# A change to a kernel

A Trainium2 kernel in raw Bass. Each change is traced through the code before it is run; then its result is given, and at the end why.

## The inputs

From the reference program:

~~~python
kernel_name = 'mk_conv_attn_hybrid_d4_conv_nhwc96_4543e3'
~~~

The reference program's inputs, by name, type and shape:

~~~text
x: float32 [4, 64, 64, 96]
L0_conv_in_proj_w: float32 [384, 96]
L0_conv_conv_w: float32 [192, 1, 3, 3]
L0_conv_conv_b: float32 [192]
L0_conv_x_proj_w: float32 [4, 38, 192]
L0_conv_dt_w: float32 [4, 192, 6]
L0_conv_dt_b: float32 [4, 192]
L0_conv_A_logs: float32 [768, 16]
L0_conv_Ds: float32 [768]
L0_conv_ln_w: float32 [192]
L0_conv_ln_b: float32 [192]
L0_conv_out_proj_w: float32 [96, 192]
L1_conv_in_proj_w: float32 [384, 96]
L1_conv_conv_w: float32 [192, 1, 3, 3]
L1_conv_conv_b: float32 [192]
L1_conv_x_proj_weight: float32 [4, 38, 192]
L1_conv_dt_projs_weight: float32 [4, 192, 6]
L1_conv_dt_projs_bias: float32 [4, 192]
L1_conv_A_logs: float32 [768, 16]
L1_conv_Ds: float32 [768]
L1_conv_ln_gamma: float32 [192]
L1_conv_ln_beta: float32 [192]
L1_conv_out_proj_w: float32 [96, 192]
L2_attn_Wqkv: float32 [96, 288]
L2_attn_bqkv: float32 [288]
L2_attn_Wff: float32 [96, 96]
L2_attn_bff: float32 [96]
L2_ffn_W1: float32 [384, 96]
L2_ffn_b1: float32 [384]
L2_ffn_W2: float32 [96, 384]
L2_ffn_b2: float32 [96]
L3_attn_Wqkv: float32 [96, 288]
L3_attn_bqkv: float32 [288]
L3_attn_Wff: float32 [96, 96]
L3_attn_bff: float32 [96]
L3_ffn_W1: float32 [384, 96]
L3_ffn_b1: float32 [384]
L3_ffn_W2: float32 [96, 384]
L3_ffn_b2: float32 [96]
~~~

## The kernel

This version passes the check below. Parts that the changes do not touch are left out, as marked.

~~~python
from contextlib import ExitStack
import concourse.bass as bass
from concourse import mybir
ALU = mybir.AluOpType
ACT = mybir.ActivationFunctionType
F32 = mybir.dt.float32
BF16 = mybir.dt.bfloat16
F16 = mybir.dt.float16
F8 = mybir.dt.float8e5
CH = 96
SIDE = 64
L = SIDE * SIDE
PAD = SIDE + 2
D = 2 * CH
NS = 16
RANK = 6
K = 4
TAPS = 9
HID = 4 * CH
HT = HID // 128
T = 1024
B = 512
NCH = L // T
STEPS = K * NCH
DB = 32
NQ = NS // 4
NG = 3
GT = 2 * NQ
NT = NG * GT
NP = NT // 2
TAIL = NCH - 1
RS, RH, RD, RP = 2, 3, 3, 4
C8 = L // B
ROWS = B // SIDE
XD = CH
XROWS = CH + RANK
YB, SLOT, PB, SB = 0, 1, 5, 6
# ... lines 38 to 44 stand in the diff
def windows(order):
    out = [[("pre", 0)]]
    for s in range(len(order) + 1):
        p, r = divmod(s, 4)
# ... lines 49 to 56 left out
        attn = [("attn", n) for n in layers]
        post = [("post", s - 1)] if s else []
# ... lines 59 to 78 stand in the diff
        self.saves, self.outs, self.loads = n["saves"], n["outs"], n["loads"]
        self.loaded, self.saved = loaded, saved
def jobs_of(order, plan):
    flat = [job for jobs in plan for job in jobs]
    done = {"pre": 0, "post": 0, "attn": 0, "saves": 0, "outs": 0, "loads": 0}
    out, held = {}, None
    for i, (kind, n) in enumerate(flat):
        follows = flat[i + 1] if i + 1 < len(flat) else None
        loaded = saved = False
        if kind == "pre":
            b, l = order[n]
            loaded = l == 0 or held != b
# ... lines 91 to 96 stand in the diff
            b, l = divmod(n, 2)
            loaded = held != b
            saved = l == 0 and follows != ("attn", n + 1)
# ... lines 100 to 143 left out
SUMS = (1, 3, 0, 2, K)
SUM_AT = (0, 2, 4, 8, 10)
# ... lines 146 to 151 stand in the diff
    nb = a["x"].shape[0]
    order = scan_order(nb)
    plan = windows(order)
    NSC = len(order)
    W = NSC * STEPS
# ... lines 157 to 161 left out
    x_d = dram("x_d", [nb, CH, L])
    t_d = dram("t_d", [nb, 2, CH, L])
    bc_d = dram("bc_d", [2, 2 * NS, T])
    ctx = ExitStack()
    with ctx:
        def sb(name, shape, dt=F32):
            return ctx.enter_context(nc.sbuf_tensor(name, shape, dt))
        def sem(name):
            return ctx.enter_context(nc.semaphore(name))
        def after(e, s, n):
            if n > 0:
# ... lines 173 to 181 stand in the diff
        dec = sb("dec", [128, RD, T])
        hs = sb("hs", [128, RH, T])
        pr = sb("pr", [128, RP, T])
        crep = sb("crep", [128, NQ, T])
# ... lines 186 to 192 stand in the diff
        wz = sb("wz", [CH, 2, D])
        cb = sb("cb", [CH, 2, 2])
        xp = sb("xp", [CH, 2, 2, K, XROWS])
# ... lines 196 to 227 left out
        g2 = sb("g2", [CH, 1])
        rstd = sb("rstd", [CH, 1])
# ... lines 230 to 247 stand in the diff
        selb_f = durf[0:CH, 384:896].rearrange("p (q n) -> p q n", q=NQ)
        neg_f = durf[0:CH, 896:1088].rearrange("p (v n) -> p v n", v=2)
        w1_f = durf[0:CH, 1088:1856].rearrange("p (l n) -> p l n", l=2)
        w2_f = durf[:, 1856:2432].rearrange("p (l m n) -> p l m n", l=2, m=HT)
# ... lines 252 to 255 left out
        ps = ctx.enter_context(nc.psum_tensor("ps", [128, 8, B], F32))
# ... lines 257 to 259 left out
        def lane(c, overlapped):
            return lanes[0 if overlapped else c % LANES]
        def through(m, c, overlapped):
# ... lines 263 to 275 stand in the diff
            return v.rearrange("p (r w) -> p r w", w=SIDE)
        w_in = sem("w_in")
# ... lines 278 to 280 left out
        xd_p, xd_a = sem("xd_p"), sem("xd_a")
        s_a, sub_p = sem("s_a"), sem("sub_p")
        z_p, z_a = sem("z_p"), sem("z_a")
        sp_a = sem("sp_a")
        du_g = sem("du_g")
        c_out = sem("c_out")
# ... lines 287 to 299 left out
        x_in = sem("x_in")
        st_v = sem("st_v")
        gn_v, gn_p, gn_a = sem("gn_v"), sem("gn_p"), sem("gn_a")
        nz_a = sem("nz_a")
        cu_p = sem("cu_p")
# ... lines 305 to 315 stand in the diff
        x_out = sem("x_out")
        ac_p, as_a, av_p, ar_a, at_v = sem("ac_p"), sem("as_a"), sem("av_p"), sem("ar_a"), sem("at_v")
# ... lines 318 to 324 left out
        o_out = sem("o_out")
        after_wait_p, after_wait_v, after_wait_a = sem("after_wait_p"), sem("after_wait_v"), sem("after_wait_a")
        before = jobs_of(order, plan)
# ... lines 328 to 352 left out
        def landed(m, c, one, of_lane, size, overlapped):
            return (one, size * (m + 1)) if overlapped else (of_lane[c % LANES], size * (c // LANES + 1))
# ... lines 355 to 359 left out
        def _(sp):
# ... lines 361 to 392 left out
            def load_x(done, src):
                after(sp, cu_p, C8 * UNITS * done.pre)
                after(sp, x_out, 16 * done.saves)
                after(sp, o_out, 16 * done.outs)
                sp.wait_ge(set_g, 1)
                sp.dma_start(xb[:, 1:1 + SIDE, 1:1 + SIDE], rows(src)).then_inc(x_in, 16)
# ... lines 399 to 411 left out
                            sp.dma_start(z_d[j].rearrange("(h p) t -> p h t", h=2)[:, :, cols], cst[:, 1]).then_inc(uz_out, 16)
                    yield
# ... lines 414 to 426 stand in the diff
                    if k == K:
                        src, dst = u_d[j][ch, B * c:B * (c + 1)], buf[:, h, :]
                    elif l == 0 and k % 2 == 1:
                        src = y_d[j, k][ch, :].rearrange("p (w r) -> p w r", r=SIDE)[:, :, ROWS * c:ROWS * (c + 1)]
                        dst = buf[:, h, :].rearrange("p (w r) -> p w r", r=ROWS)
                    else:
                        src, dst = y_d[j, k][ch, B * c:B * (c + 1)], buf[:, h, :]
                    sp.dma_start(dst, src).then_inc(arrived, 16)
            def post(j, overlapped):
                b, l = order[j]
                done = before["post", j]
                sp.wait_ge(y_out, 32 * NG * STEPS * (j + 1))
                after(sp, uz_out, 32 * C8 * done.pre)
                after(sp, fy_a, C8 * done.attn)
# ... lines 441 to 465 stand in the diff
                            arrived, _ = landed(m, c, zq_in, zqt_in, 32, overlapped)
                            for h in range(2):
                                sp.dma_start(lane(c, overlapped).zq[:, h, :], z_d[j][CH * h:CH * (h + 1), B * c:B * (c + 1)]).then_inc(arrived, 16)
                        if s == 38 and done.saved:
                            sp.wait_ge(px_v, m + 1)
                            sp.dma_start(rows(x_d[b])[:, ROWS * c:ROWS * (c + 1), :], chunk(c)).then_inc(x_out, 16)
                    yield
            def attn(N, overlapped):
# ... lines 474 to 480 left out
                for tick in range(a1_ticks(overlapped)):
                    for c in range(C8):
                        if overlapped and tick - a1_every(overlapped) * c == 6:
                            sp.wait_ge(at_v, M + c + 1)
                            sp.dma_start(t_d[b, l][:, B * c:B * (c + 1)], tnl[c % 2][0:CH, :]).then_inc(t_out[c % 2], 16)
# ... lines 486 to 491 left out
                for tick in range(A2_TICKS):
                    if overlapped and tick < C8:
                        after(sp, ao_p, M + tick - 1)
                        sp.wait_ge(kv_p, 2 * (M + C8))
                        sp.dma_start(tnl[tick % 2][0:CH, :], t_d[b, l][:, B * tick:B * (tick + 1)]).then_inc(t_in[tick % 2], 16)
                    yield
                for tick in range(ff_ticks(overlapped)):
                    for c in range(C8):
                        if tick - ff_every(overlapped) * c == 17 and (l == 1 or done.saved):
                            sp.wait_ge(fx_g, M + c + 1)
                            to, landed = (out[b], o_out) if l else (x_d[b], x_out)
                            sp.dma_start(rows(to)[:, ROWS * c:ROWS * (c + 1), :], chunk(c)).then_inc(landed, 16)
                    yield
            stages = {"pre": pre, "post": post, "attn": attn}
            def load_u(w):
                s, k, c = w // STEPS, w % STEPS // NCH, w % NCH
                l = order[s][1]
                need = 2 * (c + 1) if k == 0 else C8
                for h in range(2):
                    after(sp, ga_a, 2 * (w - 1) + h + 1)
                    sp.wait_ge(uz_out, 32 * (C8 * s + need))
                    ch = slice(CH * h, CH * (h + 1))
                    t0 = image_block(l, k, c, T)
                    if l == 0 and k % 2 == 1:
                        src = rows(u_d[s][ch, :])[:, :, t0 // SIDE:(t0 + T) // SIDE]
                        dst = ust[:, h, :].rearrange("p (h w) -> p h w", h=SIDE)
# ... lines 518 to 533 stand in the diff
                after(sp, exp_a, GT * (G - 1))
                after(sp, scan_v, GT * (G - 1))
                for j in range(2):
# ... lines 537 to 539 left out
                    sp.dma_start(dtr[:, 2 * (G % 2) + j, :], src.unsqueeze(1).to_broadcast([DB, 4, T])).then_inc(dt_in[G % 2], 16)
                for j in range(2):
                    h, jj = divmod(2 * g + j, NG)
                    sp.wait_ge(du_g, 2 * w + h + 1)
                    src = us[DB * jj:DB * (jj + 1), half(h, w), :]
                    sp.dma_start(dur[:, 2 * (G % 2) + j, :], src.unsqueeze(1).to_broadcast([DB, 4, T])).then_inc(du_in[G % 2], 16)
            def store_y(g, w):
# ... lines 547 to 549 left out
                for hf in range(2):
                    t0 = image_block(order[s][1], k, 2 * c + hf, B)
                    sp.dma_start(y_d[s, k][2 * DB * g:2 * DB * (g + 1), t0:t0 + B],
# ... lines 553 to 562 stand in the diff
                if w % STEPS == STEPS - 1:
                    run(side)
                for i in range(NT):
                    if i == 0:
                        load_group(1, w)
# ... lines 568 to 574 stand in the diff
                    if i == 4 and w:
                        store_y(2, w - 1)
                    if i == 8:
                        load_group(2, w)
                    if i == 12:
                        store_y(0, w)
# ... lines 581 to 588 stand in the diff
                            load_c((i - 19) // 2, w + 1)
                    next(side, None)
# ... lines 591 to 593 left out
            sp.wait_ge(o_out, 16 * C8 * nb)
        @block.tensor
        def _(pe):
# ... lines 597 to 602 left out
            def pre(j, overlapped):
# ... lines 604 to 608 left out
                for tick in range(PRE_GN):
                    if tick == 6:
                        pe.wait_ge(gn_v, 4 * done.pre + 1)
                        pe.matmul(ps[0:CH, SB, 0:1], grp[:, :], mv[:, 0:1], start=True, stop=True).then_inc(gn_p, 1)
                    if tick == 8:
                        pe.wait_ge(gn_v, 4 * done.pre + 3)
                        pe.matmul(ps[0:CH, SB + 1, 0:1], grp[:, :], g2[:, :], start=True, stop=True).then_inc(gn_p, 1)
# ... lines 616 to 639 left out
            def post(j, overlapped):
# ... lines 641 to 643 left out
                if not overlapped:
                    pe.wait_ge(scan_v, W * NT)
                for tick in range(post_ticks(overlapped)):
                    for c in range(C8):
                        s = tick - post_every(overlapped) * c
                        m = C8 * done.post + c
# ... lines 650 to 657 stand in the diff
                            for h in range(2):
                                v = buf[:, h, :]
# ... lines 660 to 663 left out
                            mm.then_inc(sm_p, 1)
                        if s == 15:
                            if overlapped:
                                pe.wait_ge(ys_a, m + 1)
                            else:
                                pe.wait_ge(yt_v, c + 1)
# ... lines 670 to 679 left out
                        if s == 35:
                            pe.wait_ge(pg_g, m + 1)
# ... lines 682 to 685 left out
            def attn(N, overlapped):
# ... lines 687 to 747 left out
                for tick in range(ff_ticks(overlapped)):
                    for c in range(C8):
# ... lines 750 to 759 left out
                        if s in (6, 7, 8):
# ... lines 761 to 763 left out
                            if r == 2:
                                pe.wait_ge(f1_a, HT * m + 1)
# ... lines 766 to 768 left out
                        if s == 12:
                            pe.wait_ge(fc_a, m + 1)
                            pe.wait_ge(f1_a, HT * m + 2)
# ... lines 772 to 778 left out
            def x_dbl(hf, w):
                s, k = w // STEPS, w % STEPS // NCH
                l = order[s][1]
                pe.wait_ge(ga_a, 2 * w + 2)
                after(pe, z_a, 4 * w + 2 * hf)
                for h in range(2):
                    mm = pe.matmul(ps[0:XROWS, PB, :], xp[:, l, h, k, :], us[:, half(h, w), B * hf:B * (hf + 1)],
                                   start=(h == 0), stop=(h == 1))
                mm.then_inc(xd_p, 1)
            def residue(r, hf, w):
                pe.wait_ge(s_a, 6 * w + 3 * hf + r + 1)
                pe.matmul(ps[0:CH, PB, :], neg[:, r, :], sbc[:, w % 2, B * hf:B * (hf + 1)],
                          start=False, stop=True, skip_group_check=True).then_inc(sub_p, 1)
            def steps(h, hf, w):
                s, k = w // STEPS, w % STEPS // NCH
                if h == 0:
                    pe.wait_ge(s_a, 6 * w + 3 * hf + 3)
# ... lines 796 to 802 stand in the diff
                if i == 0:
                    pe.wait_ge(s_a, 6 * w + 6)
# ... lines 805 to 809 left out
            def reduce2(m):
# ... lines 811 to 815 left out
                for hf in range(2):
                    for j in range(2):
                        strip = 2 * hf + j
# ... lines 819 to 824 stand in the diff
                    residue(0, hf, w)
                    residue(1, hf, w)
                    steps(0, hf, w)
                    steps(1, hf, w)
# ... lines 829 to 834 stand in the diff
                if w % STEPS == STEPS - 1:
                    run(side)
                for i in range(NT):
                    n = w * NT + i
                    if n + 1 < W * NT and not on_pool(n + 1):
                        fill(n + 1)
# ... lines 841 to 854 stand in the diff
            run(beside(plan[NSC + 1], stages, False))
        @block.scalar
        def _(act):
# ... lines 858 to 861 left out
            def pre(j, overlapped):
                b, l = order[j]
                done = before["pre", j]
                N = done.pre
                for _ in range(x_lead(done, overlapped)):
                    yield
                for tick in range(PRE_GN):
                    if tick == 9:
                        act.wait_ge(gn_p, 2 * N + 2)
                        act.activation(rstd[:, :], ps[0:CH, SB + 1, 0:1], ACT.Ln, bias=eps[:, :]).then_inc(gn_a, 1)
                        act.wait_ge(gn_a, 2 * N + 1)
                        act.activation(rstd[:, :], rstd[:, :], ACT.Exp, scale=-0.5).then_inc(gn_a, 1)
                    if 11 <= tick < 15:
                        act.wait_ge(gn_v, 4 * N + 4)
                        if l == 1:
                            act.wait_ge(x_out, 16 * done.saves)
                        for c in (2 * (tick - 11), 2 * (tick - 11) + 1):
                            act.activation(chunk(c), chunk(c), ACT.Identity, scale=rstd[:, :], bias=nbias[:, :]).then_inc(nz_a, 1)
                    yield
                for tick in range(conv_ticks(overlapped)):
                    for c in range(C8):
                        n = C8 * N + c
                        for v in range(UNITS):
                            if tick == unit_tick(c, v, overlapped) + 1:
# ... lines 886 to 891 left out
                                else:
                                    act.activation(cst[:, 1, v // 2, :], ps[0:CH, SB, :], ACT.Identity).then_inc(ev_a, 1)
# ... lines 894 to 900 left out
            def post(j, overlapped):
                b, l = order[j]
                N = before["post", j].post
# ... lines 904 to 929 left out
            def attn(N, overlapped):
# ... lines 931 to 935 left out
                for tick in range(a1_ticks(overlapped)):
                    for c in range(C8):
# ... lines 938 to 950 left out
                        if s in (7, 8):
# ... lines 952 to 954 left out
                            act.activation(v.kvs[:, 2 * r:2 * r + 2, :], ps[:, v.bank + r, 0:2 * D].rearrange("p (t n) -> p t n", n=D),
                                           ACT.Identity).then_inc(kv_a, 1)
# ... lines 957 to 959 left out
                for tick in range(ff_ticks(overlapped)):
                    for c in range(C8):
# ... lines 962 to 974 left out
                        if s in (7, 8, 9):
                            r = s - 7
                            act.wait_ge(f1_p, HT * m + r + 1)
                            act.activation(v.h16[:, r, :], ps[:, v.bank + r % 2, :], ACT.Identity).then_inc(f1_a, 1)
                        if s == 10:
                            for r in range(HT):
                                act.wait_ge(f1_a, HT * m + r + 1)
                                act.activation(v.h16[:, r, :], v.h16[:, r, :], ACT.Relu, bias=b1q[:, l, r:r + 1]).then_inc(fh_a, 1)
                            act.wait_ge(fh_a, HT * (m + 1))
                            after(act, f2_p, through(m, c, overlapped))
                            act.sem_inc(after_wait_a, 1)
                            act.activation(v.hq, v.h16, ACT.Identity, saturate=False).then_inc(fc_a, 1)
                        if s == 13:
                            act.wait_ge(f2_p, m + 1)
                            after(act, fx_g, through(m, c, overlapped))
                            act.activation(v.y16, ps[0:CH, v.bank + 1, :], ACT.Identity).then_inc(fy_a, 1)
                            act.wait_ge(fy_a, m + 1)
                            act.activation(v.y16, v.y16, ACT.Identity, bias=b2q[:, l:l + 1]).then_inc(fb_a, 1)
                    yield
            stages = {"pre": pre, "post": post, "attn": attn}
# ... lines 995 to 1001 stand in the diff
                    ins = act.activation(dst, src, ACT.Identity)
# ... lines 1003 to 1011 stand in the diff
                else:
                    after(act, fill_p, others(NT * (w - 1)))
# ... lines 1014 to 1023 stand in the diff
                act.sem_inc(after_wait_a, 1)
                act.preload_act_table(ACT.Softplus)
                act.wait_ge(z_a, 4 * w + 4)
                for h in range(2):
                    v = de[:, half(h, w), :]
                    act.activation(v, v, ACT.Softplus, bias=dtb[:, order[s][1], k, h:h + 1]).then_inc(sp_a, 1)
                act.preload_act_table_set("natural_log_exp_and_others")
            def decay(n):
                w, i = divmod(n, NT)
                s, k = w // STEPS, w % STEPS // NCH
                G = n // GT
                if i % GT == 0:
                    act.wait_ge(dt_in[G % 2], 32 * (G // 2 + 1))
# ... lines 1037 to 1043 left out
                act.activation(to, dtr[:, 2 * (G % 2) + i % 2, :], ACT.Exp,
                               scale=ac[:, order[s][1], k, i:i + 1]).then_inc(exp_a, 1)
            def keep(n):
                w, i = divmod(n, NT)
                if w % NCH < TAIL:
                    act.wait_ge(scan_v, n + 1)
                    act.activation(carry[:, i:i + 1], hs[:, n % RH, T - 1:T], ACT.Identity).then_inc(carry_a, 1)
            def collect(E):
                w, g = divmod(E, NG)
                s, k = w // STEPS, w % STEPS // NCH
                act.wait_ge(red_p, NP * w + NQ * (g + 1))
                after(act, y_out, 32 * E)
# ... lines 1056 to 1061 stand in the diff
                for hf in range(2):
                    states_in(hf, w)
                    for r in range(3):
                        split(r, hf, w)
                    keep_z(0, hf, w)
                    keep_z(1, hf, w)
# ... lines 1068 to 1073 stand in the diff
                if w % STEPS == 0:
                    side = beside(plan[w // STEPS + 1], stages, True)
                if w % STEPS == STEPS - 1:
                    run(side)
                for i in range(NT):
# ... lines 1079 to 1085 left out
                    if i == 3 and w:
                        collect(NG * w - 1)
# ... lines 1088 to 1105 stand in the diff
        @block.vector
        def _(dve):
# ... lines 1108 to 1117 left out
            dve.tensor_tensor(dsum[:, :, :], ds_k[:, :, 0, :], ds_k[:, :, 1, :], ALU.add).then_inc(set_v, 1)
            for k in range(2, K):
                dve.wait_ge(set_v, k - 1)
                dve.tensor_tensor(dsum[:, :, :], dsum[:, :, :], ds_k[:, :, k, :], ALU.add).then_inc(set_v, 1)
# ... lines 1122 to 1131 left out
            dve.memset(sd[CH:CH + 1, 2048:3072], 1.0).then_inc(set_v, 1)
            def pre(j, overlapped):
                b, l = order[j]
                done = before["pre", j]
                N = done.pre
                for _ in range(x_lead(done, overlapped)):
                    yield
                for tick in range(PRE_GN):
                    if 1 <= tick < 5:
                        if done.loaded:
                            dve.wait_ge(x_in, 16 * (done.loads + 1))
                        else:
                            dve.wait_ge(px_v, C8 * done.post)
# ... lines 1145 to 1151 left out
                    if tick == 7:
                        dve.wait_ge(gn_p, 2 * N + 1)
                        dve.wait_ge(gn_v, 4 * N + 1)
                        dve.tensor_tensor(gd[:, :], mv[:, 0:1], ps[0:CH, SB, 0:1], ALU.subtract).then_inc(gn_v, 1)
                        dve.wait_ge(gn_v, 4 * N + 2)
                        dve.scalar_tensor_tensor(g2[:, :], gd[:, :], gd[:, 0:1], mv[:, 1:2], ALU.mult, ALU.add).then_inc(gn_v, 1)
# ... lines 1158 to 1164 left out
            def post(j, overlapped):
                N = before["post", j].post
                for tick in range(post_ticks(overlapped)):
                    for c in range(C8):
                        s = tick - post_every(overlapped) * c
                        m = C8 * N + c
                        v = lane(c, overlapped)
# ... lines 1172 to 1178 stand in the diff
                            dve.tensor_tensor(buf[2], buf[2], buf[3], ALU.add).then_inc(ya_v, 1)
                            dve.wait_ge(ya_v, 3 * c + 2)
# ... lines 1181 to 1186 left out
                            dve.tensor_tensor(v.ys, buf[0], buf[4], ALU.add).then_inc(yt_v, 1)
                        if s == 24:
                            dve.wait_ge(pr_a, 2 * m + 2)
                            dve.wait_ge(xc_a, m + 1)
                            for h in range(2):
                                ins = dve.tensor_tensor(v.ys[:, h, :], v.ys[:, h, :], ps[0:CH, v.bank, :], ALU.mult)
# ... lines 1193 to 1200 stand in the diff
                done = before["attn", N]
                M = C8 * N
                for _ in range(x_lead(done, overlapped)):
                    yield
                if not overlapped and l == 0:
                    dve.wait_ge(exp_a, W * NT)
                    dve.memset(dtr[CH:CH + 1, :, :], 1.0)
                for tick in range(a1_ticks(overlapped)):
                    for c in range(C8):
# ... lines 1210 to 1219 left out
                        if s == 11:
                            dve.wait_ge(am_p, m + 1)
                            if c == 0:
                                after(dve, mid_v, 3 * N)
                                dve.tensor_copy(macc, ps[0:CH, v.bank + 1, 0:CH]).then_inc(am_v, 1)
                            else:
                                dve.wait_ge(am_v, m)
                                dve.tensor_tensor(macc, macc, ps[0:CH, v.bank + 1, 0:CH], ALU.add).then_inc(am_v, 1)
                    yield
                dve.wait_ge(am_v, M + C8)
                dve.tensor_tensor(tbd, macc, mask[:, :], ALU.mult).then_inc(mid_v, 1)
                yield
                dve.wait_ge(mid_p, 2 * N + 1)
                dve.tensor_copy(mm_, ps[0:CH, SB, 0:CH]).then_inc(mid_v, 1)
                yield
                dve.wait_ge(mid_p, 2 * N + 2)
                dve.tensor_copy(pp, ps[0:CH + 1, SB + 1, 0:CH]).then_inc(mid_v, 1)
# ... lines 1237 to 1257 left out
            def inp(n):
                i, G = n % NT, n // GT
# ... lines 1260 to 1263 left out
            def states(n):
# ... lines 1265 to 1269 left out
                if on_pool(n):
                    G = n // GT
# ... lines 1272 to 1292 left out
        def _(pool):
# ... lines 1294 to 1300 left out
            def post(j, overlapped):
                N = before["post", j].post
# ... lines 1303 to 1311 left out
            def attn(N, overlapped):
# ... lines 1313 to 1339 left out
            def input_on_pool(n):
                w, G, j = n // NT, n // GT, n % 2
# ... lines 1342 to 1430 left out
~~~

## The check

Each version is built for the chip and then run in the instruction-level simulator with its race detector on. The run must end, and the outputs must be finite and agree with the reference within bounds. A version can fail by a data race, a semaphore race, a deadlock, NaN or inf, wrong values, a read of memory that it has not written, or a refusal by the build. The simulator fills memory that was never written with NaN and refuses most reads of bytes that still belong to an earlier tile.

## Change 1, to the kernel above

~~~diff
--- before.py
+++ after.py
@@ -38,7 +38,6 @@
 UNITS = 4
 MM = 2 * TAPS + 2
 UEND = (TAPS - 1, TAPS, 2 * TAPS, 2 * TAPS + 1)
-RK = 3
 def scan_order(nb):
     assert nb % 2 == 0
     return [(b, l) for p in range(0, nb, 2) for l in range(2) for b in (p, p + 1)]
@@ -59,20 +58,18 @@
         out.append(post + (pre + attn if r in (1, 2) and s < len(order) else attn + pre))
     return out
 class Lane:
-    def __init__(self, bank, sums, rest, attn):
+    def __init__(self, bank, gate, attn, at):
         half = "p (h t) -> p h t"
         self.bank = bank
-        self.yk = [sums[0:CH, 2 * B * r:2 * B * (r + 1)].rearrange(half, h=2) for r in range(RK)]
-        self.zq = rest[0:CH, 0:1024].rearrange(half, h=2)
-        self.ys = rest[0:CH, 1024:2048].rearrange(half, h=2)
-        self.xch = rest[0:CH, 2048:2560]
+        self.zq = gate[0:CH, 0:1024].rearrange(half, h=2)
+        self.ys = gate[0:CH, 1024:2048].rearrange(half, h=2)
         self.xa = attn[0:CH, 0:B]
         self.sq = attn[0:CH, B:2 * B]
         self.kvs = attn[:, 1024:1792].rearrange("p (t n) -> p t n", n=D)
-        self.xq = attn[0:CH, 3072:3200].bitcast(F8)
-        self.h16 = attn[:, 3200:3968].bitcast(F16).rearrange("p (m t) -> p m t", m=HT)
-        self.hq = attn[:, 1792:2176].bitcast(F8).rearrange("p (m t) -> p m t", m=HT)
-        self.y16 = attn[0:CH, 2176:2432].bitcast(F16)
+        self.h16 = attn[:, 1024:1792].bitcast(F16).rearrange("p (m t) -> p m t", m=HT)
+        self.hq = attn[:, at:at + 384].bitcast(F8).rearrange("p (m t) -> p m t", m=HT)
+        self.xq = attn[0:CH, at + 384:at + 512].bitcast(F8)
+        self.y16 = attn[0:CH, at + 512:at + 768].bitcast(F16)
 class Job:
     def __init__(self, n, loaded, saved):
         self.pre, self.post, self.attn = n["pre"], n["post"], n["attn"]
@@ -91,6 +88,7 @@
             held = None
         elif kind == "post":
             b, l = order[n]
+            loaded = True
             saved = l == 0 or follows != ("attn", 2 * b)
             held = b
         else:
@@ -146,6 +144,8 @@
 A1_EVERY, A2_EVERY, FF_EVERY = 9, 1, 12
 LANES = 3
 POST_LANES, A1_LANES, FF_LANES = 13, 4, 6
+def prep_places(w):
+    return (8, 11, 2, 21) if w % STEPS == 0 else (-10, -6, 4, 14)
 def conv_rate(overlapped):
     return 1 if overlapped else 4
 def build_program(nc, a, out):
@@ -173,9 +173,9 @@
                 e.wait_ge(s, n)
         xb = sb("xb", [CH, PAD, PAD])
         ust = sb("ust", [CH, 2, T])
-        us = sb("us", [CH, 3, T])
-        de = sb("de", [CH, 3, T])
-        xdf = sb("xdf", [XROWS, T])
+        us = sb("us", [CH, 4, T])
+        de = sb("de", [CH, 4, T])
+        xdf = sb("xdf", [XROWS, B])
         sbc = sb("sbc", [CH, 2, T], BF16)
         dtr = sb("dtr", [128, 4, T])
         dur = sb("dur", [128, 4, T])
@@ -186,7 +186,7 @@
         yst = sb("yst", [128, B])
         brep = sb("brep", [128, T])
         carry = sb("carry", [128, NT])
-        sd = sb("sd", [128, 5632])
+        sd = sb("sd", [128, 4096])
         tapw = sb("tapw", [XROWS, 2 * TAPS * D])
         tap = tapw[0:CH, :].rearrange("p (l t d) -> p l t d", l=2, t=TAPS)
         dtw = tapw[XD:XROWS, 0:2 * K * D].rearrange("p (l k d) -> p l k d", l=2, k=K)
@@ -230,18 +230,18 @@
         nbias = sb("nbias", [CH, 1])
         def flat(v):
             return v[:, :, :].rearrange("p r t -> p (r t)")
-        lanes = [Lane(SB, sd[:, 0:3072], sd[:, 3072:5632], sd),
-                 Lane(SLOT, flat(hs), flat(pr), flat(pr)),
-                 Lane(SLOT + 2, flat(dec), flat(crep), flat(crep))]
-        lanes[0].hq = sd[:, 3968:4352].bitcast(F8).rearrange("p (m t) -> p m t", m=HT)
-        lanes[0].y16 = sd[0:CH, 4352:4608].bitcast(F16)
+        lanes = [Lane(SB, sd[:, 2048:4096], sd, 3072),
+                 Lane(SLOT, flat(pr), flat(pr), 2048),
+                 Lane(SLOT + 2, flat(crep), flat(crep), 2048)]
+        yk = [sd[0:CH, 1024 * r:1024 * (r + 1)].rearrange("p (h t) -> p h t", h=2) for r in range(3)]
+        ykt = [v[0:CH, r, :].rearrange("p (h t) -> p h t", h=2) for v in (hs, dec, us) for r in range(3)]
         cst = sd[0:CH, 0:2048].rearrange("p (v h t) -> p v h t", v=2, h=2)
         tnl = [sd[0:CH + 1, 2048 + B * r:2048 + B * (r + 1)] for r in range(2)]
         tnt = [dtr[0:CH + 1, c // 2, B * (c % 2):B * (c % 2 + 1)] for c in range(C8)]
-        macc = sd[0:CH, 4608:4704]
-        tbd = sd[0:CH, 4704:4800]
-        mm_ = sd[0:CH, 4800:4896]
-        pp = sd[0:CH + 1, 4896:4992]
+        macc = sd[0:CH, 1792:1888]
+        tbd = sd[0:CH, 1888:1984]
+        mm_ = sd[0:CH, 3840:3936]
+        pp = sd[0:CH + 1, 3936:4032]
         convb = dtr[0:CH, :, :].rearrange("p r t -> p (r t)")[:, 0:2 * TAPS * D].rearrange("p (l t d) -> p l t d", l=2, t=TAPS)
         durf = dur[:, :, :].rearrange("p r t -> p (r t)")
         wx = durf[0:CH, 0:2 * D].rearrange("p (l d) -> p l d", l=2)
@@ -263,13 +263,15 @@
             return m - min(c, 0 if overlapped else LANES - 1)
         def tn(c, overlapped):
             return tnl[c % 2] if overlapped else tnt[c]
-        def sum_buffer(e, e0, overlapped):
+        def sum_buffer(m, n, overlapped):
             if overlapped:
-                return lanes[0].yk[e % RK], yk_in[e % RK], 32 * (e // RK + 1)
-            n, r = divmod(e - e0, RK * LANES)
-            return lanes[r // RK].yk[r % RK], ykt_in[r], 32 * (n + 1)
+                i = n % 5
+                r = i % 3
+                return yk[r], yk_in[r], 32 * (m + 1 if r == 2 else 2 * m + i // 3 + 1)
+            t, r = divmod(n, len(ykt))
+            return ykt[r], ykt_in[r], 32 * (t + 1)
         def half(h, w):
-            return 0 if h == 0 else 1 + w % 2
+            return 2 * (w % 2) + h
         def chunk(c):
             return xb[:, 1 + ROWS * c:1 + ROWS * (c + 1), 1:1 + SIDE]
         def rows(v):
@@ -305,11 +307,11 @@
         ev_a = sem("ev_a")
         silu_a = sem("silu_a")
         uz_out = sem("uz_out")
-        yk_in = [sem(f"yk_in{r}") for r in range(RK)]
+        yk_in = [sem(f"yk_in{r}") for r in range(3)]
         ya_v, yt_v = sem("ya_v"), sem("yt_v")
-        ykt_in = [sem(f"ykt_in{r}") for r in range(RK * LANES)]
-        xch_in, zq_in = sem("xch_in"), sem("zq_in")
-        xcht_in, zqt_in = [sem(f"xcht_in{r}") for r in range(LANES)], [sem(f"zqt_in{r}") for r in range(LANES)]
+        ykt_in = [sem(f"ykt_in{r}") for r in range(3 * LANES)]
+        zq_in = sem("zq_in")
+        zqt_in = [sem(f"zqt_in{r}") for r in range(LANES)]
         sm_p, ys_a, ct_p, xc_a = sem("sm_p"), sem("ys_a"), sem("ct_p"), sem("xc_a")
         pv_p, pr_a, pt_v, pf_a, pg_g, pj_p, px_v = (sem("pv_p"), sem("pr_a"), sem("pt_v"), sem("pf_a"),
                                                    sem("pg_g"), sem("pj_p"), sem("px_v"))
@@ -414,13 +416,14 @@
             def post_load(j, n, overlapped):
                 l = order[j][1]
                 c, i = divmod(n, 5)
-                e0 = 5 * C8 * before["post", j].post
-                e = e0 + n
-                if overlapped:
-                    after(sp, sm_p, e - RK + 1)
+                m = C8 * before["post", j].post + c
+                if not overlapped:
+                    after(sp, yt_v, (n - len(ykt)) // 5 + 1)
+                elif i == 2:
+                    after(sp, pg_g, m)
                 else:
-                    after(sp, yt_v, (n - RK * LANES) // 5 + 1)
-                buf, arrived, _ = sum_buffer(e, e0, overlapped)
+                    after(sp, sm_p, 5 * m + (-1, 0, 0, 1, 2)[i])
+                buf, arrived, _ = sum_buffer(m, n, overlapped)
                 for h in range(2):
                     ch = slice(CH * h, CH * (h + 1))
                     k = SUMS[i]
@@ -441,25 +444,19 @@
                 if not overlapped:
                     sp.wait_ge(scan_v, W * NT)
                     sp.wait_ge(red_p, W * NP)
-                for n in range(RK if overlapped else RK * LANES):
+                for n in range(3 if overlapped else len(ykt)):
                     post_load(j, n, overlapped)
-                x = a["x"][b] if l == 0 else x_d[b]
+                load_x(done, a["x"][b] if l == 0 else x_d[b])
                 for tick in range(post_ticks(overlapped)):
                     for c in range(C8):
                         s = tick - post_every(overlapped) * c
                         m = C8 * done.post + c
-                        if s == 2:
-                            after(sp, px_v, through(m, c, overlapped))
-                            after(sp, x_out, 16 * done.saves)
-                            after(sp, o_out, 16 * done.outs)
-                            arrived, _ = landed(m, c, xch_in, xcht_in, 16, overlapped)
-                            sp.dma_start(lane(c, overlapped).xch, x[:, B * c:B * (c + 1)]).then_inc(arrived, 16)
                         if overlapped and s in (3, 5):
-                            post_load(j, 5 * c + RK + (s - 3) // 2, True)
-                        if overlapped and s in (12, 14, 16) and c + 1 < C8:
-                            post_load(j, 5 * (c + 1) + (s - 12) // 2, True)
+                            post_load(j, 5 * c + 3 + (s - 3) // 2, True)
+                        if overlapped and s in (12, 14, 31) and c + 1 < C8:
+                            post_load(j, 5 * (c + 1) + (12, 14, 31).index(s), True)
                         if not overlapped and s == 12:
-                            for n in range(5 * c + RK * LANES, min(5 * (c + 1) + RK * LANES, 5 * C8)):
+                            for n in range(5 * c + len(ykt), min(5 * (c + 1) + len(ykt), 5 * C8)):
                                 post_load(j, n, False)
                         if s == 22:
                             sp.wait_ge(pv_p, m + 1)
@@ -518,16 +515,16 @@
                     else:
                         src, dst = u_d[s][ch, t0:t0 + T], ust[:, h, :]
                     sp.dma_start(dst, src).then_inc(ust_in[h], 16)
-            def store_c(w):
-                sp.wait_ge(xd_a, 2 * w + 2)
-                sp.dma_start(bc_d[w % 2], xdf[0:2 * NS, :]).then_inc(c_out, 16)
+            def store_c(hf, w):
+                sp.wait_ge(xd_a, 2 * w + hf + 1)
+                sp.dma_start(bc_d[w % 2, :, B * hf:B * (hf + 1)], xdf[0:2 * NS, :]).then_inc(c_out, 16)
             def load_c(q, w):
                 after(sp, prod_g, NT * (w - 1) + 2 * GT + 2 * q + 2)
-                sp.wait_ge(c_out, 16 * (w + 1))
+                sp.wait_ge(c_out, 32 * (w + 1))
                 sp.dma_start(crep[:, q, :], bc_d[w % 2, NS + 4 * q:NS + 4 * q + 4, :].partition_broadcast(DB)).then_inc(crep_in[q], 16)
             def load_b(w):
                 after(sp, bup_g, 2 * NG * w)
-                sp.wait_ge(c_out, 16 * (w + 1))
+                sp.wait_ge(c_out, 32 * (w + 1))
                 sp.dma_start(brep[:, :], bc_d[w % 2, NS - 4:NS, :].partition_broadcast(DB)).then_inc(brep_in, 16)
             def load_group(g, w):
                 G = NG * w + g
@@ -553,10 +550,12 @@
                                  yst[64 * hf:64 * (hf + 1), :]).then_inc(y_out, 16)
             run(beside(plan[0], stages, False))
             load_u(0)
-            store_c(0)
+            store_c(0, 0)
+            store_c(1, 0)
             for q in range(NQ - 1):
                 load_c(q, 0)
             load_group(0, 0)
+            load_u(1)
             for w in range(W):
                 if w % STEPS == 0:
                     side = beside(plan[w // STEPS + 1], stages, True)
@@ -568,7 +567,7 @@
                     if i == 1:
                         load_b(w)
                         load_c(NQ - 1, w)
-                        if w + 1 < W and (w == 0 or (w + 1) % STEPS == 0):
+                        if w + 1 < W and (w + 1) % STEPS == 0:
                             load_u(w + 1)
                     if i == 6 and w + 2 < W and (w + 2) % STEPS:
                         load_u(w + 2)
@@ -581,8 +580,10 @@
                     if i == 20:
                         store_y(1, w)
                     if w + 1 < W:
-                        if i == 13:
-                            store_c(w + 1)
+                        if i == (8 if (w + 1) % STEPS == 0 else 0):
+                            store_c(0, w + 1)
+                        if i == (13 if (w + 1) % STEPS == 0 else 10):
+                            store_c(1, w + 1)
                         if i == 18:
                             load_group(0, w + 1)
                         if i in (19, 21, 23):
@@ -650,8 +651,8 @@
                         bank = lane(c, overlapped).bank
                         if overlapped and s in SUM_AT:
                             i = SUM_AT.index(s)
-                            k, e = SUMS[i], 5 * m + i
-                            buf, arrived, n = sum_buffer(e, 5 * C8 * done.post, overlapped)
+                            k = SUMS[i]
+                            buf, arrived, n = sum_buffer(m, 5 * c + i, overlapped)
                             pe.wait_ge(arrived, n)
                             if i == 0:
                                 after(pe, px_v, through(m, c, overlapped))
@@ -796,7 +797,7 @@
                     pe.wait_ge(xd_a, 2 * w + hf + 1)
                 else:
                     pe.wait_ge(z_a, 4 * w + 2 * hf + 1)
-                pe.matmul(ps[0:CH, PB, :], dtw[:, order[s][1], k, h * CH:(h + 1) * CH], xdf[XD:XROWS, B * hf:B * (hf + 1)],
+                pe.matmul(ps[0:CH, PB, :], dtw[:, order[s][1], k, h * CH:(h + 1) * CH], xdf[XD:XROWS, :],
                           start=True, stop=True, tile_position=(XD, 0)).then_inc(z_p, 1)
             def fill(n):
                 w, i = divmod(n, NT)
@@ -819,6 +820,18 @@
                         mm = pe.matmul(ps[32 * strip:32 * strip + 32, YB, :], red[:, :],
                                        pr[:, (2 * m + j) % RP, B * hf:B * (hf + 1)], start=(q == 0), stop=(q == NQ - 1))
                 mm.then_inc(red_p, 1)
+            def prepare_at(place, w):
+                if w < W:
+                    _, first, apart, second = prep_places(w)
+                    for hf, at in ((0, first), (1, second)):
+                        if place == at:
+                            x_dbl(hf, w)
+                        for r in range(2):
+                            if place == at + (1 + r) * apart:
+                                residue(r, hf, w)
+                        for h in range(2):
+                            if place == at + (3 + h) * apart:
+                                steps(h, hf, w)
             def prepare(w):
                 for hf in range(2):
                     x_dbl(hf, w)
@@ -829,6 +842,8 @@
             run(beside(plan[0], stages, False))
             prepare(0)
             fill(0)
+            for place in range(-10, 0):
+                prepare_at(place, 1)
             for w in range(W):
                 if w % STEPS == 0:
                     side = beside(plan[w // STEPS + 1], stages, True)
@@ -841,14 +856,8 @@
                     if i % 2 == 0 and n >= 4:
                         reduce2((n - 4) // 2)
                     for tick in (2 * i, 2 * i + 1):
-                        if w + 1 < W:
-                            for hf, t0 in ((0, 11), (1, 21)):
-                                if tick == t0:
-                                    x_dbl(hf, w + 1)
-                                if tick in (t0 + 2, t0 + 4):
-                                    residue((tick - t0) // 2 - 1, hf, w + 1)
-                                if tick in (t0 + 6, t0 + 8):
-                                    steps((tick - t0) // 2 - 3, hf, w + 1)
+                        prepare_at(tick, w + 1)
+                        prepare_at(tick - 2 * NT, w + 2)
                         next(side, None)
             for m in range(W * NP - 2, W * NP):
                 reduce2(m)
@@ -995,7 +1004,7 @@
             def gather(h, w):
                 s, k = w // STEPS, w % STEPS // NCH
                 act.wait_ge(ust_in[h], 16 * (w + 1))
-                G = NG * (w - 1) + 1 if h == 0 else NG * (w - 2) + 2
+                G = NG * (w - 2) + 1 + h
                 if G > 0:
                     act.wait_ge(du_in[G % 2], 32 * (G // 2 + 1))
                 for dst, src in to_scan(order[s][1], k, us[:, half(h, w), :], ust[:, h, :]):
@@ -1003,9 +1012,9 @@
                 ins.then_inc(ga_a, 1)
             def states_in(hf, w):
                 act.wait_ge(xd_p, 2 * w + hf + 1)
-                after(act, c_out, 16 * w)
-                after(act, z_p, 4 * w)
-                act.activation(xdf[:, B * hf:B * (hf + 1)], ps[0:XROWS, PB, :], ACT.Identity).then_inc(xd_a, 1)
+                after(act, c_out, 32 * w + 16 * hf)
+                after(act, z_p, 4 * w + 2 * hf)
+                act.activation(xdf[:, :], ps[0:XROWS, PB, :], ACT.Identity).then_inc(xd_a, 1)
             def split(r, hf, w):
                 if r:
                     act.wait_ge(sub_p, 4 * w + 2 * hf + r)
@@ -1014,10 +1023,10 @@
                 act.activation(sbc[:, w % 2, B * hf:B * (hf + 1)], ps[0:CH, PB, :], ACT.Identity).then_inc(s_a, 1)
             def keep_z(h, hf, w):
                 act.wait_ge(z_p, 4 * w + 2 * hf + h + 1)
-                G = NG * (w - 1) + 1 if h == 0 else NG * (w - 2) + 2
+                G = NG * (w - 2) + 1 + h
                 if G > 0:
                     act.wait_ge(dt_in[G % 2], 32 * (G // 2 + 1))
-                    act.wait_ge(du_g, 2 * (w - 1) + 1 if h == 0 else 2 * (w - 2) + 2)
+                    act.wait_ge(du_g, 2 * (w - 2) + h + 1)
                 act.activation(de[:, half(h, w), B * hf:B * (hf + 1)], ps[0:CH, PB, :], ACT.Identity).then_inc(z_a, 1)
             def softplus(w):
                 s, k = w // STEPS, w % STEPS // NCH
@@ -1056,6 +1065,23 @@
                 for dst, src in to_image(order[s][1], k, yst[:, :], ps[:, YB, :]):
                     ins = act.activation(dst, src, ACT.Identity)
                 ins.then_inc(ye_a, 1)
+            def prepare_at(place, w):
+                if w < W:
+                    gathers, first, apart, second = prep_places(w)
+                    late = apart // 2
+                    if place in (gathers, gathers + 1):
+                        gather(place - gathers, w)
+                    for hf, at in ((0, first + late), (1, second + late)):
+                        if place == at:
+                            states_in(hf, w)
+                        for r in range(3):
+                            if place == at + r * apart:
+                                split(r, hf, w)
+                        for h in range(2):
+                            if place == at + (3 + h) * apart:
+                                keep_z(h, hf, w)
+                    if place == 33:
+                        softplus(w)
             def prepare(w):
                 gather(0, w)
                 gather(1, w)
@@ -1068,6 +1094,8 @@
                 softplus(w)
             run(beside(plan[0], stages, False))
             prepare(0)
+            for place in range(-10, 0):
+                prepare_at(place, 1)
             decay(0)
             decay(1)
             for w in range(W):
@@ -1088,18 +1116,8 @@
                     if i in (11, 19):
                         collect(NG * w + (i - 11) // 8)
                     for tick in (2 * i, 2 * i + 1):
-                        if w + 1 < W:
-                            if tick in (8, 9):
-                                gather(tick - 8, w + 1)
-                            for hf, t0 in ((0, 12), (1, 22)):
-                                if tick == t0:
-                                    states_in(hf, w + 1)
-                                if tick in (t0, t0 + 2, t0 + 4):
-                                    split((tick - t0) // 2, hf, w + 1)
-                                if tick in (t0 + 6, t0 + 8):
-                                    keep_z((tick - t0) // 2 - 3, hf, w + 1)
-                            if tick == 33:
-                                softplus(w + 1)
+                        prepare_at(tick, w + 1)
+                        prepare_at(tick - 2 * NT, w + 2)
                         next(side, None)
             collect(NG * W - 1)
             run(beside(plan[NSC + 1], stages, False))
@@ -1172,7 +1190,7 @@
                         if not overlapped and s == 11:
                             buf = []
                             for n in range(5):
-                                b, arrived, count = sum_buffer(5 * m + n, 5 * C8 * N, overlapped)
+                                b, arrived, count = sum_buffer(m, 5 * c + n, overlapped)
                                 dve.wait_ge(arrived, count)
                                 buf.append(b)
                             dve.tensor_tensor(buf[0], buf[0], buf[1], ALU.add).then_inc(ya_v, 1)
@@ -1193,8 +1211,8 @@
                             ins.then_inc(pt_v, 1)
                         if s == 37:
                             dve.wait_ge(pj_p, m + 1)
-                            dve.wait_ge(*landed(m, c, xch_in, xcht_in, 16, overlapped))
-                            dve.tensor_tensor(chunk(c), rows(v.xch), rows(ps[0:CH, v.bank + 1, :]), ALU.add).then_inc(px_v, 1)
+                            dve.wait_ge(x_in, 16 * (before["post", j].loads + 1))
+                            dve.tensor_tensor(chunk(c), chunk(c), rows(ps[0:CH, v.bank + 1, :]), ALU.add).then_inc(px_v, 1)
                     yield
             def attn(N, overlapped):
                 l = N % 2
~~~

### Trace

1. Hunks in order. RK is removed. `Lane` drops `yk` and `xch` and repacks `zq`, `ys`, `h16`, `hq`, `xq`, `y16`. `jobs_of` sets `loaded = True` for post. `prep_places` is new. `us` and `de` grow from 3 to 4 slots, `xdf` shrinks to B columns, `sd` to 4096. `lanes`, `yk`, `ykt`, `macc`, `tbd`, `mm_`, `pp` are re-placed. `sum_buffer` and `half` are rewritten. Semaphores `xch_in`, `xcht_in` go. SP: `post_load`, `post`, `store_c`, `load_c`, `load_b` and load placement. PE: `post`, `steps`, `prepare_at`. ACT: `gather`, `states_in`, `keep_z`, `prepare_at`. DVE: the post sum and the final add.

2. Space. `us` and `de` each gain 4096 bytes a partition, `xdf` loses 2048 and `sd` loses 1536*4 = 6144. Net: 8192 - 8192 = 0. No growth.

3. Layout of `sd`, overlapped lane 0. `yk` holds 0:1024, 1024:2048, 2048:3072. `gate = sd[:, 2048:4096]`, so `zq` is 2048:3072 and `ys` is 3072:4096. Thus `zq` shares bytes with `yk[2]`. Does a yk[2] load meet a zq use? Slot 2 is used only by i = 2 (i%3 for i = 0..4 is 0,1,2,0,1). The i = 2 load of chunk c+1 is at s = 31 after `pg_g >= m`, where m counts that chunk, so gate m-1 is finished. The zq load at s = 22 waits `pv_p >= m+1`, which the PE issues after its sums (their `sm_p` by s = 10). The gate reader on Pool appears to be the `pg_g` producer, whose body is left out. This closes on those lines.

4. Counts of `sum_buffer`. For r = 2, one load per chunk: 32*(m+1). For r = 0: i = 0 and 3, so 32*(2m+1) and 32*(2m+2). For m = 1, i = 0: 96, the third load. Correct. m is counted over all posts, but non-overlapped posts use `ykt_in` and would not raise `yk_in`. Only the last post, `plan[NSC + 1]`, is non-overlapped, after all others. Post(s-1) for s = 1..len(order) sits in windows 1..NSC... with `out = [[("pre",0)]]` first, window s = NSC lands at index NSC+1. So one non-overlapped post. `ykt_in` starts at 0 there.

5. Slot reuse: `after(sp, sm_p, 5*m + (-1,0,0,1,2)[i])`. i = 0 into slot 0 last held i = 3 of m-1: event 5(m-1)+3, done at 5m-1. Right. i = 1 held i = 4 of m-1: 5m. Right. i = 3 held i = 0 of m: 5m+1. i = 4: 5m+2. All match. First chunk of a later post, n = 0..2 loaded before the ticks: i = 2 waits pg_g >= m, satisfied by the earlier post. But between posts, `cst` (0:2048), `tnl` and the attn regions share these bytes: the visible waits are `after(sp, uz_out, 32*C8*done.pre)` and `after(sp, fy_a, C8*done.attn)`. `fy_a` at m is the write of `y16`; a later `fb_a` and Pool's read of y16 follow. Lane 0 y16 is at = 3072+512 = 3584:3840, inside `ys` only, not yk or zq. hq 3072:3456, xq 3456:3584. `fy_a` comes after `f2_p`, hence all hq reads. h16 is in `attn[1024:1792]`, i.e. sd 1024:1792, over yk[1]; fy follows it. `ys` is written by ACT (`ys_a`); y16's `fb_a` write and Pool's read of y16 for `fx_g` are finished by then, since SP waits `fx_g` at the attention's stores before it issues the loads that the sums need. Lines 904 to 929 are left out.

6. Attn overlaps. lane 0 `kvs` and `h16` now share 1024:1792: kvs in A1, h16 in FF. The PE reads of kvs end at `am_p`, and mid and A2 follow A1 before FF. `macc` 1792:1888 and `tbd` 1888:1984 clear of 1024:1792. `mm_` 3840:3936, `pp` 3936:4032 clear of y16, which ends 3840. `xa`, `sq` are 0:1024. `tnl` 2048:3072 rows 0..96. For lanes 1 and 2: at = 2048, reach 2816 in pr's flat 4096 and crep's 4096. zq/ys 0:2048 fit.

7. The ones row: `dve.memset(sd[CH:CH + 1, 2048:3072], 1.0)`, partition 96, tnl. Does a new tile write partition 96 of 2048:3072? `yk` and `zq` are sliced 0:CH. `kvs`, `h16`, `hq` use all 128 partitions but at 1024:1792 and 3072:3456. Row 96 is kept. `pp` row 96 is written by its own copy.

8. Ring of `ykt`: hs, dec, us, three slots each; `us` has 4 slots, r in 0..2. hs 3 and dec 3 slots of T = 1024 = two halves of 512. 9 buffers. But lane 1 and 2 use pr and crep now, disjoint from hs, dec, us. `ykt` loads wait `scan_v >= W*NT` and `red_p >= W*NP`. `us` readers are PE x_dbl, load_group DMAs and Pool's or DVE's du; all precede scan_v through the last scan inputs. `pr` reads by reduce2: red_p. `crep` is read by the products on Pool, which precede red_p. The hs reads by products likewise. The last `us` slots read by `xd_p` are earlier in the chain. `after(sp, yt_v, (n - 9)//5 + 1)`: n = 9 gives yt_v >= 1, buffer 0 used by n = 0 in chunk 0. n = 13 is buffer 4, chunk 0: (4)//5+1 = 1. Right. Loads at s = 12 are for n = 5c+9..5c+13, yt_v >= c+1 produced at s = 11. Count 32*(t+1). Right.

9. Post's `load_x`. It rewrites `xb` interior for the batch after `cu_p >= C8*UNITS*done.pre`, `x_out >= 16*done.saves`, `o_out >= 16*done.outs`. Does the previous holder of xb finish? `held` becomes b, and the plan puts the post first in its window, with the previous pre (conv) done by cu_p and attention results saved or out. When the attention is not followed by the same batch, it saves. A loaded post must find the previous user saved: attn with l == 0 followed by ("attn", n+1) holds on; post after l == 1 attn: out. Post is followed in the window by pre+attn or attn+pre, and pre comes last in some windows: cu_p. Fine. Is the x_d read by post ordered after its write? load_x waits x_out for done.saves, all earlier saves. `rows(src)` of x_d: same form as existing use. x_in is one DMA per load, `x_in >= 16*(loads+1)`; `loads` is assumed incremented by `loaded` as for pre (lines left out). `set_g` covers the padding. If held already equals b, the load re-reads x from DRAM: for l = 0, a["x"]; for l = 1, x_d, saved after attn 0 of b. Post n saved unless followed by attn(2b); attn l = 0 saved unless followed by attn n+1. For l = 1 pre of b, DVE's norm overwrites xb in place after `x_out >= saves`, so x_d must hold the residual. The old code read the same x_d. Consistent.

10. Now the post save: `s == 38 and done.saved` writes chunk to x_d after px_v. Post chunk c is added in place; DVE waits the one x_in. Closed.

11. `half(h, w) = 2*(w%2)+h`: gather for w overwrites slot of w-2. Gather waits du_in for G = NG*(w-2)+1+h: h = 0 channels rows jj for groups 2g+j: h = 0 covers indices 0,1,2 thus groups 0 and 1; h = 1 indices 3..5, groups 1 and 2. G = 3(w-2)+1 and +2. Right. Semaphore du_in[G%2] >= 32*(G//2+1); G and G+2 share a slot, and the load of G+2 waits on `exp_a`/`scan_v` of earlier groups, so no mix. x_dbl's readers of us(w-2): the ACT queue's states_in(w-2) waited xd_p. du_g reads us(w-2) before? keep_z waits du_g; the gather itself needs du produced in place or read; the du DMA reads `us` after du_g, so du_in implies du_g. de: keep_z waits dt_in and du_g 2(w-2)+h+1. Right.

12. `xdf` single half. states_in(hf, w) overwrites xdf: waits c_out 32*w + 16*hf, i.e. all prior half stores; z_p 4w+2hf: prior steps. Split reads PSUM PB and writes sbc, and does not touch xdf. Order on c_out: store_c(0,w) then store_c(1,w) on one semaphore; store_c(1) waits xd_a 2w+2, which follows states_in(1), which waited c_out of half 0. So no two in flight. bc_d[w%2] reuse: crep/brep loads of w-2 finished? load_c(q,w) precede: the store at w+1 i = 0 overwrites bc_d of w-1; load_b(w-1), load_c(3, w-1) were issued at i = 1 of w-1, and their completion must be ordered. Pool's instructions of w-1 wait crep_in (the products) and brep_in (`input_on_pool`). store_c(0, w+1) follows xd_a of w+1, from ACT at place first+late = 11... For non-boundary w: first = -6, apart 4, so late = 2, states_in(0) at place -4, of window w before (tick 44 of the window w-1 for preparing w+1). Thus states_in(0, w+1) at tick 44 of window w-1, i = 22.The Trainium skill's DMA page puts ordering in the completion semaphore only. `load_group(0, w)`, issued at i = 18 of w-1, waits `scan_v >= 8*(3w-1)`, so group 0 of w-1, with its brep use, has scanned. `load_c(0, w)` waits `prod_g >= 24(w-1)+18`, so crep of q = 3 has landed. The bc_d overwrite closes.

13. Does early preparation damage `sbc`? split(0, 0, w+2) runs at place -4, tick 44 of window w, and writes `sbc[:, w % 2]`, which window w's fills read. The branch without residue has `after(act, fill_p, others(NT * (w - 1)))`; called with w+2 it asks for fills through NT*(w+1), hence all of window w. Data is safe. Can it hang? PE issues fill(n+1) at the head of i, so window w's last fill, 21, is issued at i = 20, before tick 44. ACT has by then issued the decays with its lead of two, and collect of group 1 at i = 19, so YB is free for group 2. No cycle.

14. Placement by numbers. NT = 24, so `tick - 2*NT` spans -48..-1. Non-boundary: PE x_dbl at -6, residues -2 and 2, steps 6 and 10; ACT states_in and split 0 at -4, split 1 and 2 at 0 and 4, keep_z 8 and 12. Second half: PE 14, 18, 22, 26, 30; ACT 16, 20, 24, 28, 32; softplus 33. Each PE place leads its ACT partner by 2. PB is guarded by `z_a >= 4w+2hf`. Boundary (8, 11, 2, 21): late = 1, giving the old 12 and 22. w+1 ends at 33 before w+2 starts at 38.

15. Loads. load_u(1) comes before the loop and serves gather at place -10 for w = 1. load_u(w+2) at i = 6 waits gather(w+1), which is at tick 8 at a boundary, i = 4. load_u(w+1) at i = 1 serves the boundary. SP store_c(0, w+1) at i = 0 needs ACT tick 44 of w-1; at i = 10, ACT tick 16 = i 8. ACT states_in(1) needs c_out of half 0, stored earlier. At the start, SP's two stores precede load_c, matching `c_out >= 32`. No cycle.

16. Macc now lies in `cst` (1536:2048). Its first write follows `am_p`, after kvs at 1024:1792, which also lies in cst; whatever holds kvs until `uz_out` holds macc too. That wait is in lines left out.

17. Forecast: no fault follows from the printed lines. The riskiest new access is the tick-44 write of `sbc[:, w % 2]` under window w's fills, closed by `after(act, fill_p, others(NT * (w - 1)))`. Residual doubt lies with the unprinted post spacing and Pool reads.

Verdict before the run: it passes the check (chance of passing: 75 in 100).

### Result

The version passed the check. It also gave the right result on a Trainium2 chip.

## Why change 1 passed

A near version deadlocked:

~~~text
DeadlockException: Deadlock detected!
simulate(): machine quiescent with 7 timeline(s) still parked — deadlock:
  Core 0: ACT waits for SP, SP waits for ACT.
  Core 0: ACT is stuck at I-34549 (Activation, kernel.py:1010): ust_in0 (Sem104) is 16 and must be >= 32. SP I-167 (DMACopy, kernel.py:517) would add 16, but comes 4 instructions after I-160, where SP is stuck; 126 more instructions would add to it.
  Core 0: SP is stuck at I-160 (DMACopy, kernel.py:520): xd_a (Sem108) is 2 and must be >= 3. ACT I-34555 (Activation, kernel.py:1016) would add 1, but comes 3 instructions after I-34549, where ACT is stuck; 253 more instructions would add to it.
[cut]
~~~

From that version to this one:

~~~diff
--- before.py
+++ after.py
@@ -556,4 +556,5 @@
                 load_c(q, 0)
             load_group(0, 0)
+            load_u(1)
             for w in range(W):
                 if w % STEPS == 0:
@@ -567,5 +568,5 @@
                         load_b(w)
                         load_c(NQ - 1, w)
-                        if w + 1 < W and (w == 0 or (w + 1) % STEPS == 0):
+                        if w + 1 < W and (w + 1) % STEPS == 0:
                             load_u(w + 1)
                     if i == 6 and w + 2 < W and (w + 2) % STEPS:
~~~

The riskiest spot is the early start of window 1. `prep_places(1)` returns `(-10, -6, 4, 14)`, so before its main loop ACT runs `gather(0, 1)`, which waits `ust_in[0]` >= 16*(1+1) = 32. Only `load_u(1)` supplies the second 16.

The near version issued `load_u(1)` inside SP's loop at `i == 1` of window 0, under `w == 0`. At `i == 0` the same queue first issues `store_c(0, 1)`, which waits `xd_a` >= 2*1+0+1 = 3. ACT raises `xd_a` to 3 in `states_in(0, 1)` at place -4, behind the gather at -10.

The message shows this cycle: ACT I-34549 sees `ust_in0` at 16, needing 32; SP I-160 sees `xd_a` at 2, needing 3; I-167, which would add the 16, is 4 instructions after I-160.

Here `load_u(1)` stands before `for w in range(W):`, ahead of that store. Its own `ga_a` waits, 1 and 2, are met by window 0's gathers in `prepare(0)`.

The rule comes from the code and the message: each engine issues in order, so a DMA feeding a wait must not queue behind a store that needs the waiter's later work.

The trace in hindsight. The forecast was right. Step 15 decided it: "`load_u(1)` comes before the loop and serves gather at place -10 for w = 1". That is the line the near version lacked, although step 17 ranked the `sbc` write as riskiest.

One number is false, in step 12: "from ACT at place first+late = 11". The sum is 12 at a boundary and -4 otherwise; the step goes on with -4.

Step 9 has two slips that leave its conclusion standing. The in-place norm of `xb` is on ACT, not DVE: `act.activation(chunk(c), chunk(c), ACT.Identity, scale=rstd[:, :], bias=nbias[:, :])`, behind ACT's own `x_out` wait. The `x_d` that the l = 1 post reads is the one saved by the l = 0 post, whose `saved = l == 0 or ...` is always true, not one saved after attn 0.

Steps 3, 5, 6, 8, 9, 13 and 16 rest partly on left-out lines: the Pool readers, the `kvs` readers, the `loads` count, the body of `fill` and what holds the `cst` bytes. The pass with the race detector on, and the right result on the chip, settle those doubts for this program.

To carry over. When work for the next window is moved ahead of the loop on one engine, check, for every DMA it waits for, that no earlier entry on that DMA's queue waits for the moved work.
